# A change to a kernel

A Trainium2 kernel in raw Bass. Each change is traced through the code before it is run; then its result is given, and at the end why.

## The inputs

From the reference program:

~~~python
kernel_name = 'mk_flamingo_gated_d1_seqx_r4_fb8cf6'
~~~

The reference program's inputs, by name, type and shape:

~~~text
x: float32 [16, 256, 512]
ctx_2048: float32 [16, 256, 512]
g_xattn: float32 [1]
g_ffn: float32 [1]
L0_xattn_ssm_kernel: float32 [32, 512]
L0_xattn_D: float32 [32]
L0_ffn_conv_w: float32 [512, 2]
L0_ffn_Wq: float32 [512, 256]
L0_ffn_Wk: float32 [512, 256]
L0_ffn_Wv: float32 [512, 512]
L0_ffn_Wg: float32 [512, 512]
L0_ffn_router_w: float32 [16, 32, 2]
L0_ffn_Wout: float32 [512, 512]
~~~

## The kernel

This version passes the check below. Parts that the changes do not touch are left out, as marked.

~~~python
from contextlib import ExitStack
import numpy as np
import concourse.bass as bass
from concourse import mybir
ALU = mybir.AluOpType
ACT = mybir.ActivationFunctionType
F32 = mybir.dt.float32
F32R = mybir.dt.float32r
AX_X = mybir.AxisListType.X
P = 128
EPS = 1e-5
C_ID, C_MASK, C_RANK, C_COS, C_SIN, C_COLS = 0, 128, 256, 384, 400, 416
def view(ap, dims):
    return bass.AP(tensor=ap.tensor, offset=ap.offset, ap=[ap.ap[0]] + dims)
def can_wait(value):
    return not isinstance(value, int) or value > 0
def flamingo_gated_layer(nc, x, ctx_t, g_xattn, g_ffn, ssm_kernel, ssm_D, conv_w, Wq, Wk, Wv, Wg,
                         router_w, Wout, consts, out):
    NB, ROWS, L = x.shape
    HD = NB // 2
    NH = ROWS // HD
    CH = L // P
    RH, HDV, RATIO = router_w.shape
    DK = Wq.shape[1]
    HDK = DK // RH
    DV = Wv.shape[1]
    NROT = HD // 2
    PAIRS = RH // 2
    FULL = NROT * HD * NB
    HALF = HD // 2 * NB
    EXT = (HD + NROT) * NB
    ROW = HD * NB
    K0, LOG0 = DK, 2 * DK
    V0 = LOG0 + RH
    G0 = V0 + DV
    PROJ = G0 + DV
    xg = x.rearrange("b (h j) l -> h j b l", j=HD)
    og = out.rearrange("b (h j) l -> h j b l", j=HD)
    taps_dram = nc.dram_tensor("taps_dram", (NH, 2, P + L), F32, kind="Internal")
    with ExitStack() as stack:
        def sb(name, *free):
            return stack.enter_context(nc.sbuf_tensor(name, [P, *free], F32))
        def parts(name, *free):
            return [stack.enter_context(nc.sbuf_tensor(f"{name}_{k}", [P, *free], F32R)) for k in ("high", "low")]
        def setup_sb(name, *free):
            return setup.enter_context(nc.sbuf_tensor(name, [P, *free], F32))
        def sem(name):
            return stack.enter_context(nc.semaphore(name))
        const = sb("const", C_COLS)
        w_all_p = parts("w_all", CH, PROJ)
        w_out_p = parts("w_out", CH, L)
# ... lines 52 to 54 left out
        w_mean = sb("w_mean", CH, RH)
# ... lines 56 to 69 left out
        toep = stack.enter_context(nc.sbuf_tensor("toep", [P, 2, 2, L], F32R))
        z_terms = sb("z_terms", CH, 8 * ROW)
        x2 = sb("x2", 4, L)
# ... lines 73 to 90 left out
        setup = ExitStack()
        w_all = setup_sb("w_all", CH, PROJ)
        w_out = setup_sb("w_out", CH, L)
        w_tmp = z_terms[:, :, 0:DV]
        router = setup_sb("router", RH * HDV, RATIO)
        router_d = setup_sb("router_d", RH * HDV)
        taps = setup_sb("taps", P + L)
        taps_p = setup.enter_context(nc.sbuf_tensor("taps_p", [P, 2, P + L], F32R))
        setup.close()
        y_raw = sb("y_raw", CH, P)
        qk_sb = sb("qk_sb", 2 * RH, HDK)
        rot_a = sb("rot_a", 2 * RH, HDK)
        rot_b = sb("rot_b", 2 * RH, HDK)
        v_sb = sb("v_sb", DV)
        gate_sb = sb("gate_sb", DV)
        qke = sb("qke", 2 * RH, RATIO * HDK)
        qeT = sb("qeT", CH, P)
        keT = sb("keT", CH, P)
        att = sb("att", CH, CH, P)
        o_sq = sb("o_sq", RH, HDV)
        oT = sb("oT", CH, P)
        gated = sb("gated", DV)
        out_sb = sb("out_sb", 2, L)
        yT_p = parts("yT", CH, P)
        gatedT_p = parts("gatedT", CH, P)
        bank = [stack.enter_context(nc.psum_tensor(f"bank{i}", [P, 512], F32)) for i in range(8)]
        ident = const[:, C_ID:C_ID + P]
        mask = const[:, C_MASK:C_MASK + P]
        rank = const[:, C_RANK:C_RANK + P]
        s_taps_in, s_taps_out, s_consts, s_gates, s_wv, s_weights, s_wout = (
            sem(n) for n in ("s_taps_in", "s_taps_out", "s_consts", "s_gates", "s_wv", "s_weights", "s_wout"))
        s_x = [sem(f"s_x{i}") for i in range(2)]
        s_kx = [sem(f"s_kx{i}") for i in range(2)]
        s_toep = [sem(f"s_toep{i}") for i in range(2)]
        s_stored = [sem(f"s_stored{i}") for i in range(2)]
        taps_zero, taps_high, taps_ready, gates_ready, wout_ready = (
            sem("taps_zero"), sem("taps_high"), sem("taps_ready"), sem("gates_ready"), sem("wout_ready"))
        w_step, w_centred, w_high, w_ready, half_ready = (
            sem("w_step"), sem("w_centred"), sem("w_high"), sem("w_ready"), sem("half_ready"))
        conv_last_ps = sem("conv_last_ps")
        gatedT_ps, zT_ps, out_ps, logit_ps, q_ps, v_ps, g_ps, cnt_ps = (
            sem(n) for n in ("gatedT_ps", "zT_ps", "out_ps", "logit_ps", "q_ps", "v_ps", "g_ps", "cnt_ps"))
# ... lines 133 to 156 left out
        FIRST, LAST = -2, NH
        def run(eng, step):
            def peeled(h):
                step(h // 2, h % 2, h % 4, 0 <= h - 1, 0 <= h < NH, 0 <= h + 1 < NH, h + 2 < NH)
            for h in range(FIRST, LAST + 1):
                peeled(h)
        SCORE_BANKS = (2, 4, 5, 3)
        PASSES = ((0, 0), (0, 1), (1, 0))
        block = stack.enter_context(nc.Block())
        @block.sync
        def _(eng):
            eng.dma_start(taps[0:NH, P:P + L], ssm_kernel).then_inc(s_taps_in, 16)
            eng.dma_start(d_tap[0:NH, :], ssm_D.rearrange("(h a) -> h a", a=1)).then_inc(s_taps_in, 16)
            eng.dma_start(kx[:, 0, :, :], ctx_t[0]).then_inc(s_kx[0], 16)
            eng.dma_start(const[:, :], consts).then_inc(s_consts, 16)
            eng.dma_start(x_in[:, 0, :], xg[0]).then_inc(s_x[0], 16)
            eng.dma_start(kx[:, 1, :, :], ctx_t[1]).then_inc(s_kx[1], 16)
            eng.wait_ge(taps_ready, 2)
            eng.dma_start(taps_dram.ap(), taps_p[0:NH, :, :].bitcast(F32)).then_inc(s_taps_out, 16)
            eng.wait_ge(s_taps_out, 16)
            def toeplitz(p, h):
                src = taps_dram.ap()[h, 0, :]
                src = bass.AP(tensor=src.tensor, offset=src.offset + 1, ap=[[1, P], [P + L, 2], [1, L]])
                eng.dma_start(toep[:, p, :, :].bitcast(F32), src).then_inc(s_toep[p], 16)
# ... lines 181 to 202 left out
        def _(eng):
            def transpose4(dst, src, last):
                for c in range(CH):
                    ins = nc.tensor.transpose(dst[:, c * P:(c + 1) * P], src(c), ident)
                ins.then_inc(last, 1)
            def add_transposed(h1):
                for c in range(CH):
                    if c == 0:
                        eng.wait_ge(mul_last, h1 + 1)
                    eng.wait_ge(mul_done[c], h1 + 1)
                    for i in range(2 * NROT):
                        ins = nc.tensor.matmul(bank[2][:, c * P:(c + 1) * P], z_terms[:, c, i * ROW:(i + 1) * ROW], ident,
                                               is_transpose=True, start=(c == 0 and i == 0), stop=(i == 2 * NROT - 1),
                                               skip_group_check=True)
                ins.then_inc(xo_ps, 1)
            def conv(p, lc, h1):
                for mc in range(lc + 1):
                    if lc == mc:
                        eng.wait_ge(kv_ready[mc], h1 + 1)
                    for i, (a, b) in enumerate(PASSES):
                        ins = nc.tensor.matmul(bank[lc % 2][:, :], toep[:, 1 - p, a, (lc - mc) * P:(lc - mc + 1) * P],
                                               kv_p[b][:, 1 - p, mc, 0:FULL],
                                               start=(mc == 0 and i == 0), stop=(mc == lc and i == len(PASSES) - 1))
                        if mc == lc and i == len(PASSES) - 1:
                            ins.then_inc(conv_ps[lc], 1)
            def conv_last(p, h1):
                eng.wait_ge(kv_ready[CH - 1], h1 + 1)
                for diag in range(CH):
                    for i, (a, b) in enumerate(PASSES):
                        ins = nc.tensor.matmul(bank[2][:, diag * HALF:CH * HALF], toep[:, 1 - p, a, diag * P:(diag + 1) * P],
                                               kv_p[b][:, 1 - p, 0:CH - diag, FULL:FULL + HALF],
                                               start=(diag == 0 and i == 0), stop=(diag == CH - 1 and i == len(PASSES) - 1),
                                               skip_group_check=True)
                ins.then_inc(conv_last_ps, 1)
            def project(dst, src_p, w_p, c0, cols, done, low_ready, value, passes=range(len(PASSES))):
                for i in passes:
                    a, b = PASSES[i]
                    if a == 1:
                        eng.wait_ge(low_ready, value)
                    for c in range(CH):
                        ins = nc.tensor.matmul(dst[:, 0:cols], src_p[a][:, c, :], w_p[b][:, c, c0:c0 + cols],
                                               start=(i == 0 and c == 0), stop=(i == len(PASSES) - 1 and c == CH - 1))
                        if i == len(PASSES) - 1 and c == CH - 1:
                            ins.then_inc(done, 1)
            eng.wait_ge(s_consts, 16)
            def step(t, p, q, tail, back, front, pre):
                h = 2 * t + p
                def attention_output():
                    for r in range(CH):
                        eng.wait_ge(mask_done[r], h)
                    eng.wait_ge(v_copied, h)
                    for c in range(CH):
                        for r in range(CH):
                            i = CH * c + r
                            ins = nc.tensor.matmul(bank[4][r * HDV:(r + 1) * HDV, c * P:(c + 1) * P],
                                                   v_sb[:, i * HDV:(i + 1) * HDV], att[:, r, c, :], start=True, stop=True)
                    ins.then_inc(oT_ps, 1)
                def scores():
                    eng.wait_ge(keT_sb, h + 1)
# ... lines 262 to 265 left out
                    for c in range(CH):
                        for r in range(CH):
# ... lines 268 to 270 left out
                            if c == CH - 1:
                                ins.then_inc(attn_ps[r], 1)
                if back:
                    eng.wait_ge(z_ready, h + 1)
# ... lines 275 to 293 left out
                if front:
                    if can_wait(h):
                        eng.wait_ge(mask_done[0], h)
                    elif can_wait(h + 1):
                        eng.wait_ge(x2_ready, h + 1)
                    conv_last(p, h + 1)
                if back:
                    if isinstance(h, int) and h == 0:
                        eng.wait_ge(w_ready, CH)
                    eng.wait_ge(y_high, h + 1)
                    if can_wait(h):
                        eng.wait_ge(mask_done[3], h)
# ... lines 306 to 323 left out
                if back:
                    if can_wait(h):
                        eng.wait_ge(o_normed, h)
                    project(bank[4], yT_p, w_all_p, V0, DV, v_ps, y_low, h + 1)
                if front:
                    if pre:
                        eng.wait_ge(qx_ready, h + 3)
# ... lines 331 to 336 left out
                if back:
                    if can_wait(h):
                        eng.wait_ge(mask_done[2], h)
                    project(bank[5], yT_p, w_all_p, G0, DV, g_ps, y_low, h + 1)
                    eng.wait_ge(qke_ready, h + 1)
                    eng.wait_ge(gate_ready, h + 1)
                    transpose4(bank[5], lambda c: qke[:, RH + 4 * c:RH + 4 * c + 4, :], keT_ps)
                    transpose4(bank[3], lambda c: qke[:, 4 * c:4 * c + 4, :], qeT_ps)
                if tail:
                    if isinstance(h, int) and h == 1:
                        eng.wait_ge(w_ready, CH + 1)
                    eng.wait_ge(gatedT_high, h)
                    if back:
                        eng.wait_ge(ratio_ready, h + 1)
# ... lines 351 to 357 left out
        def _(eng):
            eng.dma_start(gates[:, 0:1], g_xattn.rearrange("(a n) -> a n", a=1).partition_broadcast(P)
                          ).then_inc(s_gates, 16)
            eng.dma_start(gates[:, 1:2], g_ffn.rearrange("(a n) -> a n", a=1).partition_broadcast(P)
                          ).then_inc(s_gates, 16)
            eng.dma_start(w_conv[:, :, :], conv_w.rearrange("(c p) k -> p c k", p=P)).then_inc(s_gates, 16)
            eng.dma_start(router[:, :, :], router_w.rearrange("h v r -> (h v) r").partition_broadcast(P)
                          ).then_inc(s_wv, 16)
            eng.dma_start(w_all[:, :, V0:V0 + DV], Wv.rearrange("(c p) n -> p c n", p=P)).then_inc(s_wv, 16)
            def weights_high(c):
                if c == 0:
                    eng.wait_ge(s_weights, 48)
                    eng.wait_ge(w_centred, 1)
                eng.activation(w_all_p[0][:, c, :], w_all[:, c, :], ACT.Copy).then_inc(w_high, 1)
            def output_weights_high():
                eng.wait_ge(s_wout, 16)
                eng.wait_ge(gates_ready, 1)
                eng.activation(w_out[:, :, :], w_out[:, :, :], ACT.Copy, scale=gates[:, 1:2]).then_inc(wout_ready, 1)
                eng.wait_ge(wout_ready, 1)
                eng.activation(w_out_p[0][:, :, :], w_out[:, :, :], ACT.Copy).then_inc(w_high, 1)
            def extend(dst, src, done):
                psum = src[:, :].rearrange("p (c n) -> p c n", c=CH)
                eng.activation(dst[:, :, 0:ROW], psum, ACT.Copy)
                eng.activation(dst[:, :, ROW:EXT], psum[:, :, 0:EXT - ROW], ACT.Copy).then_inc(done, 1)
            eng.wait_ge(taps_zero, 2)
            eng.activation(taps_p[0:NH, 0, :], taps[0:NH, :], ACT.Copy).then_inc(taps_high, 1)
            def kv_round(p, c, h2):
                eng.wait_ge(kv_made[c], h2 + 1)
                if can_wait(h2 - 1):
                    eng.wait_ge(conv_ps[CH - 1], h2 - 1)
                    eng.wait_ge(conv_last_ps, h2 - 1)
                eng.activation(kv_p[0][:, p, c, :], kv[:, c % 2, :], ACT.Copy).then_inc(kv_high[c], 1)
            def step(t, p, q, tail, back, front, pre):
                h = 2 * t + p
                first_step = isinstance(h, int) and h == -2
                setup_step = isinstance(h, int) and h == -1
                if setup_step:
                    weights_high(0)
                if back:
                    eng.wait_ge(zT_ps, h + 1)
                    if can_wait(h):
                        eng.wait_ge(y_low, h)
                    elif isinstance(h, int):
                        eng.wait_ge(w_ready, CH)
                    for c in range(CH):
                        ins = eng.activation(y_raw[:, c, :], bank[7][:, c * P:(c + 1) * P], ACT.Copy,
                                             scale=w_conv[:, c, 1:2])
                    ins.then_inc(y_cur, 1)
                if pre:
                    kv_round(p, 0, h + 2)
# ... lines 408 to 415 left out
                if first_step:
                    eng.wait_ge(s_gates, 48)
                    eng.activation(gates[:, :], gates[:, :], ACT.Tanh).then_inc(gates_ready, 1)
                if setup_step:
                    weights_high(1)
                    weights_high(2)
                if back:
                    eng.wait_ge(y_conv, h + 1)
                    if can_wait(h):
                        eng.wait_ge(g_ps, h)
                    eng.activation(yT_p[0][:, :, :], y_raw[:, :, :], ACT.Silu).then_inc(y_high, 1)
                    eng.wait_ge(y_high, h + 1)
                    eng.activation(y_raw[:, :, :], y_raw[:, :, :], ACT.Silu).then_inc(y_ready, 1)
# ... lines 429 to 431 left out
                        eng.wait_ge(o_summed, h - 1)
                    eng.activation(o_sq[:, :, :], bank[4][:, :].rearrange("p (a n) -> p a n", n=HDV), ACT.Square
                                   ).then_inc(o_squared, 1)
                if isinstance(h, int) and h == 0:
                    output_weights_high()
                if first_step:
                    for w, c0, cols in ((Wq, 0, DK), (Wk, K0, DK), (Wg, G0, DV)):
                        eng.dma_start(w_all[:, :, c0:c0 + cols], w.rearrange("(c p) n -> p c n", p=P)
                                      ).then_inc(s_weights, 16)
                    eng.dma_start(w_out[:, :, :], Wout.rearrange("(c p) n -> p c n", p=P)).then_inc(s_wout, 16)
                if setup_step:
                    weights_high(3)
                if back:
                    eng.wait_ge(q_ps, h + 1)
                    if can_wait(h):
# ... lines 447 to 450 left out
                    eng.activation(qk_sb[:, RH:2 * RH, :], bank[6][:, 0:DK].rearrange("p (a n) -> p a n", n=HDK),
                                   ACT.Copy).then_inc(qk_copied, 1)
                    if can_wait(h):
                        eng.wait_ge(rth1_ready, h)
                    eng.activation(ad[:, :], bank[6][:, DK:DK + RH], ACT.Abs).then_inc(ad_ready, 1)
                    eng.wait_ge(ad_ready, h + 1)
                    eng.activation(th[:, :], ad[:, :], ACT.Tanh, scale=0.5).then_inc(th_ready, 1)
                    eng.wait_ge(th_ready, h + 1)
                    eng.activation(th1[:, :], th[:, :], ACT.Copy, bias=1.0).then_inc(th1_ready, 1)
                if pre:
                    eng.wait_ge(rstd1_ready, h + 3)
                    eng.activation(nmr1[:, :], nmu1[:, :], ACT.Copy, scale=rstd1[:, 0:1]).then_inc(nmr1_ready, 1)
                    if can_wait(h + 2):
                        eng.wait_ge(qT_ps, h + 2)
# ... lines 465 to 472 left out
                if back:
                    eng.wait_ge(v_ps, h + 1)
                    if can_wait(h):
                        eng.wait_ge(oT_ps, h)
                    eng.activation(v_sb[:, :], bank[4][:, :], ACT.Copy).then_inc(v_copied, 1)
                if pre:
                    kv_round(p, 2, h + 2)
                    kv_round(p, 3, h + 2)
# ... lines 481 to 486 left out
                if back:
                    eng.wait_ge(g_ps, h + 1)
                    if can_wait(h):
                        eng.wait_ge(gated_ready, h)
                    eng.activation(gate_sb[:, :], bank[5][:, :], ACT.Silu).then_inc(gate_ready, 1)
                if front:
                    eng.wait_ge(rstd2_ready, h + 2)
                    eng.activation(nmr2[:, :], nmu2[:, :], ACT.Copy, scale=rstd2[:, 0:1]).then_inc(nmr2_ready, 1)
                    if can_wait(h + 1):
                        eng.wait_ge(zT_ps, h + 1)
# ... lines 497 to 511 left out
        def _(eng):
            eng.memset(minus_half[:, :], -0.5).then_inc(half_ready, 1)
            eng.wait_ge(half_ready, 1)
            eng.wait_ge(s_consts, 16)
            def products(t, p, c, h2):
                if c == 0:
                    eng.wait_ge(s_kx[p], 16 * (t + 2))
                if c >= 2:
                    eng.wait_ge(kv_ready[c - 2], h2 + 1)
                elif can_wait(h2):
                    eng.wait_ge(kv_ready[c + 2], h2)
                eng.tensor_tensor(view(kv[:, c % 2, 0:FULL], [[ROW, NROT], [1, ROW]]),
                                  view(kx[:, p, c, 0:ROW], [[0, NROT], [1, ROW]]),
                                  view(kx[:, p, c, 0:ROW], [[NB, NROT], [1, ROW]]), ALU.mult)
                eng.tensor_tensor(kv[:, c % 2, FULL:FULL + HALF], kx[:, p, c, 0:HALF],
                                  kx[:, p, c, HALF:2 * HALF], ALU.mult).then_inc(kv_made[c], 1)
            def kv_rest(p, c, h2):
                eng.wait_ge(kv_high[c], h2 + 1)
                eng.tensor_tensor(kv_p[1][:, p, c, :], kv[:, c % 2, :], kv_p[0][:, p, c, :].bitcast(F32), ALU.subtract
                                  ).then_inc(kv_ready[c], 1)
            def rsqrt(dst, src, n, ready, value, done):
                eng.wait_ge(ready, value)
                eng.tensor_tensor(dst[:, 0:n], src[:, 0:n], minus_half[:, 0:n], ALU.pow).then_inc(done, 1)
            def step(t, p, q, tail, back, front, pre):
                h = 2 * t + p
# ... lines 537 to 545 left out
                if back:
# ... lines 547 to 549 left out
                    eng.tensor_tensor(rot_a[:, :, :], qk_sb[:, :, :], view(const[:, C_COS:C_COS + 1], [[0, 2 * RH], [1, HDK]]),
                                      ALU.mult).then_inc(rot_prod, 1)
                    hf = HDK // 2
                    for a in range(2):
                        s = const[:, C_SIN + a * hf:C_SIN + a * hf + 1]
                        eng.tensor_tensor(rot_b[:, :, a * hf:(a + 1) * hf], qk_sb[:, :, (1 - a) * hf:(2 - a) * hf],
                                          view(s, [[0, 2 * RH], [1, hf]]), ALU.mult).then_inc(rot_prod, 1)
                    eng.wait_ge(rot_prod, 3 * h + 3)
                    eng.tensor_tensor(rot_a[:, :, :], rot_a[:, :, :], rot_b[:, :, :], ALU.add).then_inc(rot_ready, 1)
                if pre:
                    products(t, p, 2, h + 2)
# ... lines 561 to 567 left out
        def _(eng):
            eng.memset(taps[0:NH, 0:P], 0.0).then_inc(taps_zero, 1)
            eng.wait_ge(s_taps_in, 32)
            eng.tensor_tensor(taps[0:NH, P:P + 1], taps[0:NH, P:P + 1], d_tap[0:NH, :], ALU.add).then_inc(taps_zero, 1)
            eng.memset(u[:, :], 0.0).then_inc(taps_ready, 1)
            eng.wait_ge(taps_high, 1)
            eng.tensor_tensor(taps_p[0:NH, 1, :], taps[0:NH, :], taps_p[0:NH, 0, :].bitcast(F32), ALU.subtract
                              ).then_inc(taps_ready, 1)
            def prepare_weights():
                wv = w_all[:, :, V0:V0 + DV]
                eng.wait_ge(s_wv, 32)
                eng.tensor_tensor(router_d[:, :], router[:, :, 1], router[:, :, 0], ALU.subtract).then_inc(w_step, 1)
                eng.wait_ge(w_step, 1)
                eng.tensor_tensor(w_tmp, wv, view(router_d[:, 0:1], [[0, CH], [1, DV]]), ALU.mult
                                  ).then_inc(w_step, 1)
                eng.wait_ge(w_step, 2)
                for c in range(CH):
                    eng.tensor_reduce(w_all[:, c, LOG0:LOG0 + RH],
                                  w_tmp[:, c, :].rearrange("p (h v) -> p h v", v=HDV), AX_X, ALU.add
                                      ).then_inc(w_step, 1)
                for c in range(CH):
                    eng.tensor_reduce(w_mean[:, c, :], wv[:, c, :].rearrange("p (h v) -> p h v", v=HDV), AX_X, ALU.add
                                      ).then_inc(w_step, 1)
                eng.wait_ge(w_step, 2 + 2 * CH)
                eng.tensor_scalar(w_mean[:, :, :], w_mean[:, :, :], 1.0 / HDV, None, ALU.mult).then_inc(w_step, 1)
                eng.wait_ge(w_step, 3 + 2 * CH)
                for c in range(CH):
                    per_head = wv[:, c, :].rearrange("p (h v) -> p h v", v=HDV)
                    ins = eng.tensor_tensor(per_head, per_head, view(w_mean[:, c, 0:1], [[1, RH], [0, HDV]]), ALU.subtract)
                ins.then_inc(w_centred, 1)
            def weights_low(c):
                eng.wait_ge(w_high, c + 1)
                eng.tensor_tensor(w_all_p[1][:, c, :], w_all[:, c, :], w_all_p[0][:, c, :].bitcast(F32), ALU.subtract
                                  ).then_inc(w_ready, 1)
            def output_weights_low():
                eng.wait_ge(w_high, CH + 1)
                eng.tensor_tensor(w_out_p[1][:, :, :], w_out[:, :, :], w_out_p[0][:, :, :].bitcast(F32), ALU.subtract
                                  ).then_inc(w_ready, 1)
            def multiply(p, lc, h1):
                eng.wait_ge(conv_ps[lc], h1 + 1)
                if lc == 0:
                    eng.wait_ge(qx_ready, h1 + 1)
                    if can_wait(h1):
                        eng.wait_ge(xo_ps, h1)
                q = qx[:, 1 - p, lc, 0:1]
                y = bank[lc % 2]
                eng.tensor_tensor(view(z_terms[:, lc, 0:1], [[ROW, NROT], [1, ROW]]),
                                  view(y[:, 0:1], [[ROW, NROT], [1, ROW]]),
                                  view(q, [[NB, NROT], [1, ROW]]), ALU.mult)
                first = 4 * ROW + NB
                eng.tensor_tensor(view(z_terms[:, lc, first:first + 1], [[ROW + NB, NROT - 1], [1, ROW]]),
                                  view(y[:, ROW:ROW + 1], [[ROW, NROT - 1], [1, ROW]]),
                                  view(q, [[0, NROT - 1], [1, ROW]]), ALU.mult).then_inc(mul_done[lc], 1)
            def mask_scores(r):
                eng.tensor_tensor(att[:, r, :, :], bank[SCORE_BANKS[r]][:, :].rearrange("p (c n) -> p c n", c=CH),
                                  view(mask[:, 0:1], [[0, CH], [1, P]]), ALU.mult).then_inc(mask_done[r], 1)
            def expand():
                eng.tensor_tensor(view(qke[:, 0, 0:1], [[RATIO * HDK, 2 * RH], [HDK, RATIO], [1, HDK]]),
                                  view(rot_a[:, 0, 0:1], [[HDK, 2 * RH], [0, RATIO], [1, HDK]]),
                                  view(sel[:, 0, 0, 0:1], [[RATIO, 2 * RH], [1, RATIO], [0, HDK]]),
                                  ALU.mult).then_inc(qke_ready, 1)
            def multiply_last(p, h1):
                eng.wait_ge(conv_last_ps, h1 + 1)
                y = view(bank[2][:, 0:1], [[HALF, CH], [NB, 4], [1, NB]])
                q = qx[:, 1 - p, 0, :]
                a, b = 4 * ROW, 7 * ROW + HALF
                eng.tensor_tensor(view(z_terms[:, 0, a:a + 1], [[8 * ROW, CH], [ROW + NB, 4], [1, NB]]), y,
                                  view(q[:, HALF:HALF + 1], [[EXT, CH], [NB, 4], [1, NB]]), ALU.mult)
                eng.tensor_tensor(view(z_terms[:, 0, b:b + 1], [[8 * ROW, CH], [NB, 4], [1, NB]]), y,
                                  view(q[:, 0:1], [[EXT, CH], [NB, 4], [1, NB]]), ALU.mult).then_inc(mul_last, 1)
            def step(t, p, q, tail, back, front, pre):
                h = 2 * t + p
# ... lines 640 to 642 left out
                if back:
                    eng.wait_ge(y_cur, h + 1)
                    for c in range(CH):
                        cur = y_raw[:, c, :].rearrange("p (j l) -> p j l", l=NB)[:, :, 1:NB]
                        prev = bank[7][:, c * P:(c + 1) * P].rearrange("p (j l) -> p j l", l=NB)[:, :, 0:NB - 1]
                        ins = eng.scalar_tensor_tensor(out=cur, in0=prev, scalar=w_conv[:, c, 0:1], in1=cur,
                                                       op0=ALU.mult, op1=ALU.add)
                    ins.then_inc(y_conv, 1)
                if front:
                    multiply(p, 1, h + 1)
                if setup_step:
                    weights_low(1)
                if back:
                    eng.wait_ge(y_high, h + 1)
                    eng.wait_ge(y_ready, h + 1)
                    eng.tensor_tensor(yT_p[1][:, :, :], y_raw[:, :, :], yT_p[0][:, :, :].bitcast(F32), ALU.subtract
                                      ).then_inc(y_low, 1)
                if pre:
                    eng.wait_ge(s_x[p], 16 * (t + 2))
                    eng.bn_stats(stats1[:, :], x_in[:, p, :]).then_inc(bn1_done, 1)
                    eng.wait_ge(bn1_done, h + 3)
# ... lines 664 to 668 left out
                    eng.tensor_scalar(nmu1[:, :], mv1[:, 0:1], -1.0, None, ALU.mult)
                    eng.tensor_scalar(ve1[:, :], mv1[:, 1:2], EPS, None, ALU.add).then_inc(ve1_ready, 1)
                if front:
                    multiply(p, 2, h + 1)
                if tail:
                    eng.wait_ge(o_squared, h)
                    eng.tensor_reduce(o_var[:, :], o_sq[:, :, :], AX_X, ALU.add).then_inc(o_summed, 1)
                    eng.wait_ge(o_summed, h)
                    eng.wait_ge(eps_ready, h)
                    eng.scalar_tensor_tensor(out=o_ve[:, :], in0=o_var[:, :], scalar=1.0 / HDV, in1=eps_w[:, :],
                                             op0=ALU.mult, op1=ALU.add).then_inc(o_ve_ready, 1)
                if front:
                    multiply_last(p, h + 1)
                if back:
# ... lines 683 to 688 left out
                    eng.tensor_scalar(sel[:, :, :, 1], d, 0.0, None, ALU.is_gt)
                    eng.tensor_scalar(u[:, :], bank[6][:, DK:DK + RH], 0.0, 0.5, ALU.is_gt, ALU.subtract).then_inc(u_ready, 1)
                if setup_step:
                    weights_low(2)
                if isinstance(h, int) and h == 0:
                    output_weights_low()
                if isinstance(h, int) and h == -2:
                    prepare_weights()
                    weights_low(0)
                if tail:
                    eng.wait_ge(o_rstd_ready, h)
                    if can_wait(h - 1):
                        eng.wait_ge(gatedT_ps, h - 1)
                    eng.tensor_tensor(gated[:, :].rearrange("p (a n) -> p a n", n=HDV),
                                      bank[4][:, :].rearrange("p (a n) -> p a n", n=HDV),
                                      view(o_rstd[:, 0:1], [[1, RH], [0, HDV]]), ALU.mult).then_inc(o_normed, 1)
                    eng.wait_ge(o_normed, h)
                    eng.wait_ge(gate_ready, h)
                    eng.tensor_tensor(gated[:, :], gated[:, :], gate_sb[:, :], ALU.mult).then_inc(gated_ready, 1)
                if back:
                    eng.wait_ge(th1_ready, h + 1)
# ... lines 710 to 712 left out
                if back:
                    eng.wait_ge(cnt_ps, h + 1)
                    eng.wait_ge(rth1_ready, h + 1)
                    eng.tensor_tensor(ratio[:, :], rth1[:, :], bank[6][:, 0:RH], ALU.mult).then_inc(ratio_ready, 1)
                    eng.wait_ge(ratio_ready, h + 1)
                    eng.scalar_tensor_tensor(out=eps_w[:, :], in0=ratio[:, :], scalar=4 * EPS, in1=ratio[:, :],
                                             op0=ALU.mult, op1=ALU.mult).then_inc(eps_ready, 1)
                    eng.wait_ge(rot_ready, h + 1)
                    if can_wait(h):
                        eng.wait_ge(keT_ps, h)
                        eng.wait_ge(qeT_ps, h)
                    expand()
                if front:
                    eng.wait_ge(xo_ps, h + 2)
                    if isinstance(h, int) and h == -1:
                        eng.wait_ge(gates_ready, 1)
                    eng.scalar_tensor_tensor(out=x2[:, (q + 1) % 4, :], in0=bank[2][:, :], scalar=gates[:, 0:1],
                                             in1=x_in[:, 1 - p, :], op0=ALU.mult, op1=ALU.add).then_inc(x2_ready, 1)
                    eng.wait_ge(x2_ready, h + 2)
                    eng.bn_stats(stats2[:, :], x2[:, (q + 1) % 4, :]).then_inc(bn2_done, 1)
                    eng.wait_ge(bn2_done, h + 2)
                    eng.memset(held[:, :], 0.0)
# ... lines 735 to 738 left out
                    eng.tensor_scalar(nmu2[:, :], mv2[:, 0:1], -1.0, None, ALU.mult)
                    eng.tensor_scalar(ve2[:, :], mv2[:, 1:2], EPS, None, ALU.add).then_inc(ve2_ready, 1)
                if tail:
                    eng.wait_ge(gatedT_high, h)
                    eng.tensor_tensor(gatedT_p[1][:, :, :], bank[7][:, :].rearrange("p (c n) -> p c n", c=CH),
                                      gatedT_p[0][:, :, :].bitcast(F32), ALU.subtract).then_inc(gatedT_ready, 1)
                if setup_step:
                    weights_low(3)
                if isinstance(h, int) and h == 0:
                    eng.wait_ge(w_ready, CH + 1)
                if tail:
                    eng.wait_ge(out_ps, h)
                    if not isinstance(h, int) or h >= 3:
# ... lines 752 to 754 left out
                if back:
                    for r in range(CH):
                        eng.wait_ge(attn_ps[r], h + 1)
                        if r == 0 and can_wait(h):
                            eng.wait_ge(oT_ps, h)
                        mask_scores(r)
            run(eng, step)
def shape_constants(NB, HDK):
    p = np.arange(P)
    pos = p % NB
    same = (p[:, None] // NB == p[None, :] // NB) & (pos[:, None] <= pos[None, :])
    inv = (np.float32(1.0) / np.float32(10000.0) ** (np.arange(0, HDK, 2, dtype=np.float32) / np.float32(HDK)))
    f = pos[:, None].astype(np.float32) * inv[None, :].astype(np.float32)
    cos, sin = np.cos(f), np.sin(f)
    rank = same + np.diag(pos + 1.0)
    parts = [np.eye(P), same * HDK ** -0.5, rank, cos, cos, -sin, sin]
    return np.concatenate([a.astype(np.float32) for a in parts], axis=1)
_NAMES = ["x", "ctx_2048", "g_xattn", "g_ffn", "L0_xattn_ssm_kernel", "L0_xattn_D", "L0_ffn_conv_w", "L0_ffn_Wq",
          "L0_ffn_Wk", "L0_ffn_Wv", "L0_ffn_Wg", "L0_ffn_router_w", "L0_ffn_Wout"]
def context_columns(ctx, HD, NH):
    NB, ROWS, L = ctx.shape
    a = ctx.reshape(NB, NH, HD, L // P, P)[..., ::-1].transpose(1, 4, 3, 2, 0)
    a = np.concatenate([a, a[:, :, :, :HD // 2]], axis=3)
    return np.ascontiguousarray(a.reshape(NH, P, L // P, (HD + HD // 2) * NB))
def kernel(**inputs):
# ... lines 780 to 783 left out
    for name in _NAMES:
# ... lines 785 to 789 left out
        args.append(nc.dram_tensor(f"in_{name}", a.shape, mybir.dt.from_np(a.dtype), kind="ExternalInput").ap())
    c = shape_constants(inputs["x"].shape[0], inputs["L0_ffn_Wq"].shape[1] // inputs["L0_ffn_router_w"].shape[0])
    arrays["shape_consts"] = c
    args.append(nc.dram_tensor("shape_consts", c.shape, F32, kind="ExternalInput").ap())
    args.append(nc.dram_tensor("out_x", inputs["x"].shape, F32, kind="ExternalOutput").ap())
# ... lines 795 to 798 left out
~~~

## The check

Each version is built for the chip and then run in the instruction-level simulator with its race detector on. The run must end, and the outputs must be finite and agree with the reference within bounds. A version can fail by a data race, a semaphore race, a deadlock, NaN or inf, wrong values, a read of memory that it has not written, or a refusal by the build. The simulator fills memory that was never written with NaN and refuses most reads of bytes that still belong to an earlier tile.

## Change 1, to the kernel above

~~~diff
--- before.py
+++ after.py
@@ -91,42 +91,44 @@
         setup = ExitStack()
         w_all = setup_sb("w_all", CH, PROJ)
         w_out = setup_sb("w_out", CH, L)
-        w_tmp = z_terms[:, :, 0:DV]
+        w_tmp = x2
         router = setup_sb("router", RH * HDV, RATIO)
         router_d = setup_sb("router_d", RH * HDV)
         taps = setup_sb("taps", P + L)
         taps_p = setup.enter_context(nc.sbuf_tensor("taps_p", [P, 2, P + L], F32R))
         setup.close()
+        att = sb("att", CH, CH, P)
+        out_sb = sb("out_sb", 2, L)
+        gated = sb("gated", DV)
+        oT = sb("oT", CH, P)
+        o_sq = sb("o_sq", RH, HDV)
+        gatedT_p = parts("gatedT", CH, P)
+        gate_sb = sb("gate_sb", DV)
+        qeT = sb("qeT", CH, P)
+        keT = sb("keT", CH, P)
+        qke = sb("qke", 2 * RH, RATIO * HDK)
+        v_sb = sb("v_sb", DV)
         y_raw = sb("y_raw", CH, P)
         qk_sb = sb("qk_sb", 2 * RH, HDK)
         rot_a = sb("rot_a", 2 * RH, HDK)
         rot_b = sb("rot_b", 2 * RH, HDK)
-        v_sb = sb("v_sb", DV)
-        gate_sb = sb("gate_sb", DV)
-        qke = sb("qke", 2 * RH, RATIO * HDK)
-        qeT = sb("qeT", CH, P)
-        keT = sb("keT", CH, P)
-        att = sb("att", CH, CH, P)
-        o_sq = sb("o_sq", RH, HDV)
-        oT = sb("oT", CH, P)
-        gated = sb("gated", DV)
-        out_sb = sb("out_sb", 2, L)
         yT_p = parts("yT", CH, P)
-        gatedT_p = parts("gatedT", CH, P)
         bank = [stack.enter_context(nc.psum_tensor(f"bank{i}", [P, 512], F32)) for i in range(8)]
         ident = const[:, C_ID:C_ID + P]
         mask = const[:, C_MASK:C_MASK + P]
         rank = const[:, C_RANK:C_RANK + P]
-        s_taps_in, s_taps_out, s_consts, s_gates, s_wv, s_weights, s_wout = (
-            sem(n) for n in ("s_taps_in", "s_taps_out", "s_consts", "s_gates", "s_wv", "s_weights", "s_wout"))
+        s_taps_in, s_taps_out, s_consts, s_gates, s_router, s_wv, s_wqk, s_wg, s_wout = (
+            sem(n) for n in ("s_taps_in", "s_taps_out", "s_consts", "s_gates", "s_router", "s_wv", "s_wqk", "s_wg", "s_wout"))
         s_x = [sem(f"s_x{i}") for i in range(2)]
         s_kx = [sem(f"s_kx{i}") for i in range(2)]
         s_toep = [sem(f"s_toep{i}") for i in range(2)]
         s_stored = [sem(f"s_stored{i}") for i in range(2)]
         taps_zero, taps_high, taps_ready, gates_ready, wout_ready = (
             sem("taps_zero"), sem("taps_high"), sem("taps_ready"), sem("gates_ready"), sem("wout_ready"))
-        w_step, w_centred, w_high, w_ready, half_ready = (
-            sem("w_step"), sem("w_centred"), sem("w_high"), sem("w_ready"), sem("half_ready"))
+        w_step, w_logit, w_mean_done, w_centred, half_ready = (
+            sem("w_step"), sem("w_logit"), sem("w_mean_done"), sem("w_centred"), sem("half_ready"))
+        qkl_high, g_high, v_high, wout_high = (sem(n) for n in ("qkl_high", "g_high", "v_high", "wout_high"))
+        qkl_low, g_low, v_low, wout_low = (sem(n) for n in ("qkl_low", "g_low", "v_low", "wout_low"))
         conv_last_ps = sem("conv_last_ps")
         gatedT_ps, zT_ps, out_ps, logit_ps, q_ps, v_ps, g_ps, cnt_ps = (
             sem(n) for n in ("gatedT_ps", "zT_ps", "out_ps", "logit_ps", "q_ps", "v_ps", "g_ps", "cnt_ps"))
@@ -298,8 +300,8 @@
                         eng.wait_ge(x2_ready, h + 1)
                     conv_last(p, h + 1)
                 if back:
-                    if isinstance(h, int) and h == 0:
-                        eng.wait_ge(w_ready, CH)
+                    if h == 0:
+                        eng.wait_ge(qkl_low, 1)
                     eng.wait_ge(y_high, h + 1)
                     if can_wait(h):
                         eng.wait_ge(mask_done[3], h)
@@ -324,6 +326,8 @@
                 if back:
                     if can_wait(h):
                         eng.wait_ge(o_normed, h)
+                    if h == 0:
+                        eng.wait_ge(v_low, 1)
                     project(bank[4], yT_p, w_all_p, V0, DV, v_ps, y_low, h + 1)
                 if front:
                     if pre:
@@ -337,14 +341,16 @@
                 if back:
                     if can_wait(h):
                         eng.wait_ge(mask_done[2], h)
+                    if h == 0:
+                        eng.wait_ge(g_low, 1)
                     project(bank[5], yT_p, w_all_p, G0, DV, g_ps, y_low, h + 1)
                     eng.wait_ge(qke_ready, h + 1)
                     eng.wait_ge(gate_ready, h + 1)
                     transpose4(bank[5], lambda c: qke[:, RH + 4 * c:RH + 4 * c + 4, :], keT_ps)
                     transpose4(bank[3], lambda c: qke[:, 4 * c:4 * c + 4, :], qeT_ps)
                 if tail:
-                    if isinstance(h, int) and h == 1:
-                        eng.wait_ge(w_ready, CH + 1)
+                    if h == 1:
+                        eng.wait_ge(wout_low, 1)
                     eng.wait_ge(gatedT_high, h)
                     if back:
                         eng.wait_ge(ratio_ready, h + 1)
@@ -361,26 +367,23 @@
             eng.dma_start(gates[:, 1:2], g_ffn.rearrange("(a n) -> a n", a=1).partition_broadcast(P)
                           ).then_inc(s_gates, 16)
             eng.dma_start(w_conv[:, :, :], conv_w.rearrange("(c p) k -> p c k", p=P)).then_inc(s_gates, 16)
-            eng.dma_start(router[:, :, :], router_w.rearrange("h v r -> (h v) r").partition_broadcast(P)
-                          ).then_inc(s_wv, 16)
-            eng.dma_start(w_all[:, :, V0:V0 + DV], Wv.rearrange("(c p) n -> p c n", p=P)).then_inc(s_wv, 16)
-            def weights_high(c):
-                if c == 0:
-                    eng.wait_ge(s_weights, 48)
-                    eng.wait_ge(w_centred, 1)
-                eng.activation(w_all_p[0][:, c, :], w_all[:, c, :], ACT.Copy).then_inc(w_high, 1)
+            def round_weights(c0, cols, done):
+                eng.activation(w_all_p[0][:, :, c0:c0 + cols], w_all[:, :, c0:c0 + cols], ACT.Copy).then_inc(done, 1)
             def output_weights_high():
                 eng.wait_ge(s_wout, 16)
                 eng.wait_ge(gates_ready, 1)
                 eng.activation(w_out[:, :, :], w_out[:, :, :], ACT.Copy, scale=gates[:, 1:2]).then_inc(wout_ready, 1)
                 eng.wait_ge(wout_ready, 1)
-                eng.activation(w_out_p[0][:, :, :], w_out[:, :, :], ACT.Copy).then_inc(w_high, 1)
+                eng.activation(w_out_p[0][:, :, :], w_out[:, :, :], ACT.Copy).then_inc(wout_high, 1)
             def extend(dst, src, done):
                 psum = src[:, :].rearrange("p (c n) -> p c n", c=CH)
                 eng.activation(dst[:, :, 0:ROW], psum, ACT.Copy)
                 eng.activation(dst[:, :, ROW:EXT], psum[:, :, 0:EXT - ROW], ACT.Copy).then_inc(done, 1)
             eng.wait_ge(taps_zero, 2)
             eng.activation(taps_p[0:NH, 0, :], taps[0:NH, :], ACT.Copy).then_inc(taps_high, 1)
+            eng.dma_start(router[:, :, :], router_w.rearrange("h v r -> (h v) r").partition_broadcast(P)
+                          ).then_inc(s_router, 16)
+            eng.dma_start(w_all[:, :, V0:V0 + DV], Wv.rearrange("(c p) n -> p c n", p=P)).then_inc(s_wv, 16)
             def kv_round(p, c, h2):
                 eng.wait_ge(kv_made[c], h2 + 1)
                 if can_wait(h2 - 1):
@@ -391,14 +394,10 @@
                 h = 2 * t + p
                 first_step = isinstance(h, int) and h == -2
                 setup_step = isinstance(h, int) and h == -1
-                if setup_step:
-                    weights_high(0)
                 if back:
                     eng.wait_ge(zT_ps, h + 1)
                     if can_wait(h):
                         eng.wait_ge(y_low, h)
-                    elif isinstance(h, int):
-                        eng.wait_ge(w_ready, CH)
                     for c in range(CH):
                         ins = eng.activation(y_raw[:, c, :], bank[7][:, c * P:(c + 1) * P], ACT.Copy,
                                              scale=w_conv[:, c, 1:2])
@@ -416,9 +415,6 @@
                 if first_step:
                     eng.wait_ge(s_gates, 48)
                     eng.activation(gates[:, :], gates[:, :], ACT.Tanh).then_inc(gates_ready, 1)
-                if setup_step:
-                    weights_high(1)
-                    weights_high(2)
                 if back:
                     eng.wait_ge(y_conv, h + 1)
                     if can_wait(h):
@@ -432,15 +428,21 @@
                         eng.wait_ge(o_summed, h - 1)
                     eng.activation(o_sq[:, :, :], bank[4][:, :].rearrange("p (a n) -> p a n", n=HDV), ACT.Square
                                    ).then_inc(o_squared, 1)
-                if isinstance(h, int) and h == 0:
-                    output_weights_high()
+                if h == 0:
+                    eng.wait_ge(w_centred, 1)
+                    round_weights(V0, DV, v_high)
                 if first_step:
-                    for w, c0, cols in ((Wq, 0, DK), (Wk, K0, DK), (Wg, G0, DV)):
-                        eng.dma_start(w_all[:, :, c0:c0 + cols], w.rearrange("(c p) n -> p c n", p=P)
-                                      ).then_inc(s_weights, 16)
+                    for w, c0 in ((Wq, 0), (Wk, K0)):
+                        eng.dma_start(w_all[:, :, c0:c0 + DK], w.rearrange("(c p) n -> p c n", p=P)).then_inc(s_wqk, 16)
+                    eng.dma_start(w_all[:, :, G0:G0 + DV], Wg.rearrange("(c p) n -> p c n", p=P)).then_inc(s_wg, 16)
                     eng.dma_start(w_out[:, :, :], Wout.rearrange("(c p) n -> p c n", p=P)).then_inc(s_wout, 16)
                 if setup_step:
-                    weights_high(3)
+                    eng.wait_ge(s_wg, 16)
+                    round_weights(G0, DV, g_high)
+                    eng.wait_ge(s_wqk, 32)
+                    eng.wait_ge(w_logit, 1)
+                    round_weights(0, V0, qkl_high)
+                    output_weights_high()
                 if back:
                     eng.wait_ge(q_ps, h + 1)
                     if can_wait(h):
@@ -474,6 +476,8 @@
                     eng.wait_ge(v_ps, h + 1)
                     if can_wait(h):
                         eng.wait_ge(oT_ps, h)
+                    if h == 0:
+                        eng.wait_ge(wout_low, 1)
                     eng.activation(v_sb[:, :], bank[4][:, :], ACT.Copy).then_inc(v_copied, 1)
                 if pre:
                     kv_round(p, 2, h + 2)
@@ -573,36 +577,40 @@
             eng.wait_ge(taps_high, 1)
             eng.tensor_tensor(taps_p[0:NH, 1, :], taps[0:NH, :], taps_p[0:NH, 0, :].bitcast(F32), ALU.subtract
                               ).then_inc(taps_ready, 1)
-            def prepare_weights():
-                wv = w_all[:, :, V0:V0 + DV]
-                eng.wait_ge(s_wv, 32)
+            def per_head(c):
+                return w_all[:, c, V0:V0 + DV].rearrange("p (h v) -> p h v", v=HDV)
+            def router_products():
+                eng.wait_ge(s_router, 16)
                 eng.tensor_tensor(router_d[:, :], router[:, :, 1], router[:, :, 0], ALU.subtract).then_inc(w_step, 1)
                 eng.wait_ge(w_step, 1)
-                eng.tensor_tensor(w_tmp, wv, view(router_d[:, 0:1], [[0, CH], [1, DV]]), ALU.mult
+                eng.wait_ge(s_wv, 16)
+                eng.tensor_tensor(w_tmp[:, :, :], w_all[:, :, V0:V0 + DV], view(router_d[:, 0:1], [[0, CH], [1, DV]]), ALU.mult
                                   ).then_inc(w_step, 1)
+            def logit_weights():
                 eng.wait_ge(w_step, 2)
                 for c in range(CH):
-                    eng.tensor_reduce(w_all[:, c, LOG0:LOG0 + RH],
-                                  w_tmp[:, c, :].rearrange("p (h v) -> p h v", v=HDV), AX_X, ALU.add
-                                      ).then_inc(w_step, 1)
+                    ins = eng.tensor_reduce(w_all[:, c, LOG0:LOG0 + RH],
+                                            w_tmp[:, c, :].rearrange("p (h v) -> p h v", v=HDV), AX_X, ALU.add)
+                ins.then_inc(w_logit, 1)
+            def value_means():
                 for c in range(CH):
-                    eng.tensor_reduce(w_mean[:, c, :], wv[:, c, :].rearrange("p (h v) -> p h v", v=HDV), AX_X, ALU.add
-                                      ).then_inc(w_step, 1)
-                eng.wait_ge(w_step, 2 + 2 * CH)
-                eng.tensor_scalar(w_mean[:, :, :], w_mean[:, :, :], 1.0 / HDV, None, ALU.mult).then_inc(w_step, 1)
-                eng.wait_ge(w_step, 3 + 2 * CH)
+                    ins = eng.tensor_reduce(w_mean[:, c, :], per_head(c), AX_X, ALU.add)
+                ins.then_inc(w_mean_done, 1)
+                eng.wait_ge(w_mean_done, 1)
+                eng.tensor_scalar(w_mean[:, :, :], w_mean[:, :, :], 1.0 / HDV, None, ALU.mult).then_inc(w_mean_done, 1)
+            def centre_values():
+                eng.wait_ge(w_mean_done, 2)
                 for c in range(CH):
-                    per_head = wv[:, c, :].rearrange("p (h v) -> p h v", v=HDV)
-                    ins = eng.tensor_tensor(per_head, per_head, view(w_mean[:, c, 0:1], [[1, RH], [0, HDV]]), ALU.subtract)
+                    ins = eng.tensor_tensor(per_head(c), per_head(c), view(w_mean[:, c, 0:1], [[1, RH], [0, HDV]]), ALU.subtract)
                 ins.then_inc(w_centred, 1)
-            def weights_low(c):
-                eng.wait_ge(w_high, c + 1)
-                eng.tensor_tensor(w_all_p[1][:, c, :], w_all[:, c, :], w_all_p[0][:, c, :].bitcast(F32), ALU.subtract
-                                  ).then_inc(w_ready, 1)
+            def weights_low(c0, cols, high, done):
+                eng.wait_ge(high, 1)
+                eng.tensor_tensor(w_all_p[1][:, :, c0:c0 + cols], w_all[:, :, c0:c0 + cols],
+                                  w_all_p[0][:, :, c0:c0 + cols].bitcast(F32), ALU.subtract).then_inc(done, 1)
             def output_weights_low():
-                eng.wait_ge(w_high, CH + 1)
+                eng.wait_ge(wout_high, 1)
                 eng.tensor_tensor(w_out_p[1][:, :, :], w_out[:, :, :], w_out_p[0][:, :, :].bitcast(F32), ALU.subtract
-                                  ).then_inc(w_ready, 1)
+                                  ).then_inc(wout_low, 1)
             def multiply(p, lc, h1):
                 eng.wait_ge(conv_ps[lc], h1 + 1)
                 if lc == 0:
@@ -651,12 +659,14 @@
                 if front:
                     multiply(p, 1, h + 1)
                 if setup_step:
-                    weights_low(1)
+                    logit_weights()
                 if back:
                     eng.wait_ge(y_high, h + 1)
                     eng.wait_ge(y_ready, h + 1)
                     eng.tensor_tensor(yT_p[1][:, :, :], y_raw[:, :, :], yT_p[0][:, :, :].bitcast(F32), ALU.subtract
                                       ).then_inc(y_low, 1)
+                if h == 0:
+                    weights_low(V0, DV, v_high, v_low)
                 if pre:
                     eng.wait_ge(s_x[p], 16 * (t + 2))
                     eng.bn_stats(stats1[:, :], x_in[:, p, :]).then_inc(bn1_done, 1)
@@ -689,12 +699,11 @@
                     eng.tensor_scalar(sel[:, :, :, 1], d, 0.0, None, ALU.is_gt)
                     eng.tensor_scalar(u[:, :], bank[6][:, DK:DK + RH], 0.0, 0.5, ALU.is_gt, ALU.subtract).then_inc(u_ready, 1)
                 if setup_step:
-                    weights_low(2)
-                if isinstance(h, int) and h == 0:
+                    weights_low(0, V0, qkl_high, qkl_low)
+                if h == 0:
                     output_weights_low()
-                if isinstance(h, int) and h == -2:
-                    prepare_weights()
-                    weights_low(0)
+                if h == -2:
+                    router_products()
                 if tail:
                     eng.wait_ge(o_rstd_ready, h)
                     if can_wait(h - 1):
@@ -722,6 +731,8 @@
                         eng.wait_ge(keT_ps, h)
                         eng.wait_ge(qeT_ps, h)
                     expand()
+                if setup_step:
+                    value_means()
                 if front:
                     eng.wait_ge(xo_ps, h + 2)
                     if isinstance(h, int) and h == -1:
@@ -743,9 +754,10 @@
                     eng.tensor_tensor(gatedT_p[1][:, :, :], bank[7][:, :].rearrange("p (c n) -> p c n", c=CH),
                                       gatedT_p[0][:, :, :].bitcast(F32), ALU.subtract).then_inc(gatedT_ready, 1)
                 if setup_step:
-                    weights_low(3)
-                if isinstance(h, int) and h == 0:
-                    eng.wait_ge(w_ready, CH + 1)
+                    centre_values()
+                    weights_low(G0, DV, g_high, g_low)
+                if h == 0:
+                    eng.wait_ge(wout_low, 1)
                 if tail:
                     eng.wait_ge(out_ps, h)
                     if not isinstance(h, int) or h >= 3:
~~~

### Trace

1. Hunks in diff order.
 - Allocation: `w_tmp = x2`, and the tensors after `setup.close()` are reordered.
 - Semaphores: `s_weights`, `w_high` and `w_ready` become per-group semaphores.
 - TensorE: waits on `qkl_low`, `v_low`, `g_low`, `wout_low`.
 - ScalarE: router and Wv loads move after `taps_high`; rounding goes by columns (G, then Q/K/logit, then `w_out` at h=-1; V at h=0); `v_sb` gains a `wout_low` wait, and `y_raw` loses its `w_ready` wait.
 - VectorE: `prepare_weights` is split into `router_products` (h=-2), then `logit_weights`, `value_means`, `centre_values` (h=-1); the low parts go by columns.

2. Shapes from the printed lines: 512-wide banks give L=DV=512, CH=4; the 16 cos columns give HDK=16; `router[:, :, 1]` gives RATIO 2; sixteen `HDV` slices give RH=16, HDV=32, DK=256. A ROW of 128 gives NB=16, HD=8. So LOG0=512, V0=528, G0=1040, PROJ=1552.

3. Overlay. The setup tensors are released and the later ones start at the same base. Setup bytes per partition: `w_all` 0–24832, `w_out` –33024, `router` –37120, `router_d` –39168, `taps` –41728, `taps_p` –46848.
 New order: `att` 0–8192, `out_sb` –12288, `gated` –14336, `oT` –16384, `o_sq` –18432, `gatedT` –22528, `gate_sb` –24576, `qeT` –26624, `keT` –28672, `qke` –32768, `v_sb` –34816, `y_raw` –36864, `qk_sb` –38912, `rot_a` –40960, `rot_b` –43008, `yT` –47104. The sum is the old one, so the high-water mark is unchanged.

4. Does `y_raw`, first written at h=0 without `w_ready`, hit live bytes? It lies at 34816–36864, inside `router` alone. `router` is last read by the first `router_products` instruction, and VectorE then waits `w_step` 1. ScalarE waits `zT_ps` 1, which follows VectorE's h=-1 normalisation instructions through `rstd2_ready` and `nmr2`. The chain orders the write behind the read.

5. `qk_sb` covers the end of `router` and most of `router_d`. `router_d` is read by the product with increment `w_step` 2; `logit_weights` waits 2; `qkl_low` is later on VectorE; TensorE waits `qkl_low` before projecting, and `qk_sb` follows `q_ps`. `rot_a` and `rot_b` cover the rest of `router_d`, `taps` and part of `taps_p`, and follow `qk_copied`. `yT` covers `taps_p`, whose last reader is the store to `taps_dram`; the sync queue waits `s_taps_out` 16 before the Toeplitz load that convolution needs. TensorE's wait on `s_toep` is in lines left out. These bytes were read out long before h=0.

6. `v_sb` (32768–34816) overlaps the last 256 bytes of `w_out`. Its write has `if h == 0: eng.wait_ge(wout_low, 1)`, which VectorE raises on reading `w_out`. `gate_sb` lies in `w_all` and is written later on ScalarE, so it inherits that wait; `v_low` and `g_low` are earlier on the same VectorE stream.

7. `qke` is in `w_out`, written by VectorE's `expand()` after `output_weights_low`; between them it waits `ratio_ready` of a later VectorE instruction. `qeT` and `keT` follow transposes that wait `qke_ready`. `att` is written at the end of h=0, after `wait_ge(wout_low, 1)`; by then `v_high`, `g_high` and `qkl_high` have each been awaited, so ScalarE's reads of `w_all` are over too. `gated`, `o_sq`, `gatedT`, `out_sb` belong to the tail, h≥1.

8. Scratch in `x2`: shape [P,4,512] fits the product. `router_products` writes it at h=-2 and `logit_weights` reads all four rows at h=-1. The first real write at h=-1 has q=3, slot 0, later on VectorE, after `value_means` waited `w_mean_done` 1 of a later instruction. Other readers need `x2_ready`. Did the old scratch in `z_terms` initialise anything? `multiply` covers 0–512, 528–656, 672–800, 816–944; `multiply_last` covers 512–528, 656–672, 800–816, 944–960 and 960–1024. All 1024 columns are written without it.

9. Same-engine dependencies. The Trainium skill's Vector page warns that a read after a write on VectorE is not safe by order alone. `w_step` 1 guards `router_d`, 2 guards `x2`, `w_mean_done` 1 guards the sums, 2 guards the scaled means, and `w_centred` precedes ScalarE's V rounding. The centring overwrites Wv only after the product and means were read.

10. Data into the rounding: G waits `s_wg` 16; columns 0–528 wait `s_wqk` 32 (two loads of 16) and `w_logit` 1. Wv is covered by `s_wv` 16 and then `w_centred`. One semaphore now serves one group and its waits ask for the full count, as the skill's DMA page requires. `w_step` and `w_mean_done` are raised by VectorE alone.

11. TensorE operands: Q/K/logit columns after `qkl_low`, V after `v_low`, G after `g_low`, `w_out_p` after `wout_low` at h=1. Each low increment depends on its high one, so both parts are present. Lines 306–323 are left out, but follow the `qkl_low` wait.

12. Cycle at h=-1? ScalarE: round G, wait `w_logit`, round 0–528, `w_out`. VectorE reaches `logit_weights` after `multiply(p, 1)`, which needs convolutions whose `kv` was rounded at h=-2. VectorE then waits `qkl_high` after `multiply_last`, for head 0, also from h=-2. `g_high` was raised earlier still. Nothing printed in ScalarE ahead of that block needs VectorE work behind `qkl_high`.

13. Cycle at h=0? ScalarE writes `yT`, `y_raw`, then waits `w_centred` (end of VectorE h=-1) and rounds V. VectorE issues `y_low` before waiting `v_high`, so TensorE's low pass is free. `wout_low` needs `wout_high` from h=-1 and q/k results, all ahead of `v_sb` on ScalarE. TensorE's V projection waits `v_low`, early in VectorE h=0. At h=-2, `router_products` waits loads that ScalarE issued before its first step. The order resolves.

14. Remaining names: `setup_step` was already used in VectorE's step; `h` is always an int, so `h == 0` is well defined. About ten semaphores more stays below the 256 on the core, of which some are reserved. Column slices of `w_all_p` are ordinary strided operands.

15. Weighing: no fault was found. The riskiest new access is ScalarE's early `y_raw` write over setup memory, closed by its bytes lying in `router` alone and by the `zT_ps` chain; next comes `v_sb`, closed by `wout_low`. The remaining doubt is in the lines left out. The forecast is a pass.

Verdict before the run: it passes the check (chance of passing: 88 in 100).

### Result

The version passed the check. It also gave the right result on a Trainium2 chip.

## Why change 1 passed

A near version read memory that it had not written, or went out of bounds:

~~~text
RuntimeError: Attempt to read data for sbuf tensor w_out (id: 52) accessed memory that's potentially conflicting with
  - y_raw (line 42, 
~~~

From that version to this one:

~~~diff
--- before.py
+++ after.py
@@ -108,4 +108,5 @@
         keT = sb("keT", CH, P)
         qke = sb("qke", 2 * RH, RATIO * HDK)
+        v_sb = sb("v_sb", DV)
         y_raw = sb("y_raw", CH, P)
         qk_sb = sb("qk_sb", 2 * RH, HDK)
@@ -113,5 +114,4 @@
         rot_b = sb("rot_b", 2 * RH, HDK)
         yT_p = parts("yT", CH, P)
-        v_sb = sb("v_sb", DV)
         bank = [stack.enter_context(nc.psum_tensor(f"bank{i}", [P, 512], F32)) for i in range(8)]
         ident = const[:, C_ID:C_ID + P]
@@ -477,4 +477,6 @@
                     if can_wait(h):
                         eng.wait_ge(oT_ps, h)
+                    if h == 0:
+                        eng.wait_ge(wout_low, 1)
                     eng.activation(v_sb[:, :], bank[4][:, :], ACT.Copy).then_inc(v_copied, 1)
                 if pre:
~~~

The easiest break is `y_raw`, the first ScalarE write of h = 0. Its old guard `eng.wait_ge(w_ready, CH)` is gone, while VectorE still reads `w_out` later, in `output_weights_low()` at `if h == 0`.

`w_out` occupies bytes 24832 to 33024 of the released setup space. In this version `att` through `qke` fill 0 to 32768, `v_sb` takes 32768 to 34816, and `y_raw` starts at 34816, inside `router` (33024 to 37120). The 256 bytes that overlap the end of `w_out` therefore belong to `v_sb`, which is written later, behind `if h == 0: eng.wait_ge(wout_low, 1)`. VectorE raises `wout_low` on the instruction that reads `w_out`.

In the near version `v_sb` stood after `yT_p`, so `y_raw` followed `qke` at 32768 and covered those 256 bytes. The message names `w_out` as the tensor read and `y_raw` as the conflicting one. The reader is likely `output_weights_low`, since ScalarE's own reads of `w_out` come at h = -1.

The rule, that bytes of an earlier tensor may be overwritten only after its last reader, comes from the code's reuse after `setup.close()` and from the message. In the starting kernel `y_raw` sat at 0, over `w_all`, and the `w_ready` wait covered it.

The trace in hindsight. The forecast was right. Steps 3, 4 and 6 decided it: the byte map puts `y_raw` "inside `router` alone" and `v_sb` over the last 256 bytes of `w_out`, closed by `wout_low`. Recounted, all the printed offsets hold, as do the `z_terms` columns in step 8 and the ten extra semaphores in step 14.



Step 4's chain from `zT_ps` back through `rstd2_ready` and `nmr2` passes partly through left-out lines. So do step 5's wait on `s_toep`, which it says, and the order of step 12. The pass shows that the simulator met no conflict or deadlock there; the chip run gave the right result once, which does not by itself prove every ordering.

To carry over. When buffers that reuse released setup memory are reordered and a broad wait is removed, compute each new byte range, find which old tensors it covers, and check that its first write waits for their last reader, even for an overlap of 256 bytes.
